# A change to a kernel

A Trainium2 kernel in raw Bass. Each change is traced through the code before it is run; then its result is given, and at the end why.

## The inputs

From the reference program:

~~~python
kernel_name = 'mk_flamingo_gated_d1_seqx_r4_356c52'
~~~

The reference program's inputs, by name, type and shape:

~~~text
x: float32 [32, 128, 512]
ctx_2048: float32 [32, 128, 512]
g_xattn: float32 [1]
g_ffn: float32 [1]
L0_xattn_q_w: float32 [512, 512]
L0_xattn_q_b: float32 [512]
L0_xattn_k_w: float32 [512, 512]
L0_xattn_k_b: float32 [512]
L0_xattn_v_w: float32 [512, 512]
L0_xattn_v_b: float32 [512]
L0_xattn_k_img_w: float32 [512, 512]
L0_xattn_k_img_b: float32 [512]
L0_xattn_v_img_w: float32 [512, 512]
L0_xattn_v_img_b: float32 [512]
L0_xattn_o_w: float32 [512, 512]
L0_xattn_o_b: float32 [512]
L0_xattn_norm_q_w: float32 [512]
L0_xattn_norm_k_w: float32 [512]
L0_xattn_norm_k_img_w: float32 [512]
L0_ffn_W_fc: float32 [2048, 512]
L0_ffn_W_proj: float32 [512, 2048]
~~~

## The kernel

This version passes the check below. Parts that the changes do not touch are left out, as marked.

~~~python
from contextlib import ExitStack
import concourse.bass as bass
from concourse import mybir
F32 = mybir.dt.float32
F16 = mybir.dt.float16
BF16 = mybir.dt.bfloat16
ALU = mybir.AluOpType
ACT = mybir.ActivationFunctionType
AX = mybir.AxisListType
RMAX = bass.bass_isa.ReduceOp.max
P = 128
LN_EPS = 1e-5
QK_EPS = 1e-6
FFN_EPS = 2.0 ** -23
TINY = 1e-30
GROUP = 64
# ... lines 17 to 22 stand in the diff
LOG_P_SCALE = 9.70406052783923
R_MAX = 181.0
def gated_cross_attention_kernel(nc, x, ctx_t, gains, wq_t, wk_t, wv_t, wo_t, q_b, k_b, o_b, norm_q, norm_k, v_b,
                                 w_fc_t, w_proj_t, out):
    NT = x.shape[0]
    D = x.shape[2]
    C = D // P
    HID = w_fc_t.shape[2]
    M = HID // P
    HD = 32
    H = D // HD
    J = 4
    NG = NT // J
    R = 2 * P
    UP = 4
    LAG = 4
    NU = HID * D // (P * 512)
    TERN = 8
    TD = 5
    TABS = 6
    TAHEAD = 4
    assert C == 4 and M == 4 * UP and H == 16 and NT % J == 0 and J * TERN == 2 * NU
    stack = ExitStack()
    with stack:
# ... lines 47 to 52 left out
        banks = [stack.enter_context(nc.psum_tensor(f"bank{i}", [P, 512], F32)) for i in range(8)]
        score_ps = banks[0:4]
        q_ps, k_ps, v_ps, o_ps = score_ps
        up_ps = banks[4]
        mix_ps = banks[5]
        tr_a, tr_b = banks[6:8]
        ident = sb("ident", [P, P])
        ident_b = sb("ident_b", [P, P], BF16)
# ... lines 61 to 65 left out
        w_hi = [sb(f"w{n}_hi", [P, C, D], F16) for n in "qkvo"]
        w_lo = [sb(f"w{n}_lo", [P, C, D], F16) for n in "qkvo"]
        w_top = sb("w_top", [P, 4])
        w_top_all = sb("w_top_all", [P, 4])
        w_step = sb("w_step", [P, 4])
        w_scale = sb("w_scale", [P, 4])
        w1 = sb("w1", [P, C, HID], BF16)
        w2 = sb("w2", [P, M, D], BF16)
        qb_sb = sb("qb_sb", [P, D])
        kb_sb = sb("kb_sb", [P, D])
        qk_norm = sb("qk_norm", [P, D])
        o_const = sb("o_const", [P, D])
        vb_col = sb("vb_col", [P, C])
# ... lines 79 to 92 left out
        tmp_c = sb("tmp_c", [P, 4])
        x_sb = [sb(f"x_sb{i}", [P, D]) for i in range(4)]
        ctx_sb = [sb(f"ctx_sb{i}", [P, D]) for i in range(2)]
# ... lines 96 to 99 left out
        xn = sb("xn", [P, D])
        xt_hi = sb("xt_hi", [P, D], F16)
        xt_lo = sb("xt_lo", [P, D], F16)
        ctx_part = sb("ctx_part", [P, 1], BF16)
        ctx_top = sb("ctx_top", [P, 1])
# ... lines 105 to 109 left out
        ct_hi = sb("ct_hi", [P, D], F16)
        ct_lo = sb("ct_lo", [P, D], F16)
        q_raw = sb("q_raw", [P, D])
        k_raw = sb("k_raw", [P, D])
        square_out = [sb(f"square_out{i}", [P, D], BF16) for i in range(2)]
# ... lines 115 to 120 left out
        qn = sb("qn", [P, D])
        kn = sb("kn", [P, D])
        qt_hi = sb("qt_hi", [P, D], F16)
        qt_lo = sb("qt_lo", [P, D], F16)
        kt_hi = sb("kt_hi", [P, D], F16)
        kt_lo = sb("kt_lo", [P, D], F16)
        v_hi = sb("v_hi", [P, D], F16)
        v_lo = sb("v_lo", [P, D], F16)
# ... lines 129 to 135 left out
        attn = sb("attn", [P, D])
        at_hi = sb("at_hi", [P, D], F16)
        at_lo = sb("at_lo", [P, D], F16)
        xb = sb("xb", [P, D])
        x1 = [sb(f"x1_{j}", [P, D]) for j in range(LAG)]
# ... lines 141 to 144 left out
        x1n = sb("x1n", [P, D])
        ft_hi = [sb(f"ft_hi{i}", [P, C, R], F16) for i in range(2)]
        ft_lo = [sb(f"ft_lo{i}", [P, C, R], F16) for i in range(2)]
# ... lines 148 to 154 left out
        out_sb = [sb(f"out_sb{i}", [P, D]) for i in range(2)]
        big = sb("big", [P, 4 * C * 512])
        stage = [big[:, s * 2048:(s + 1) * 2048] for s in range(4)]
# ... lines 158 to 162 left out
        vb_wide = x1[0][:, :].rearrange("p (c k) -> p c k", c=C)
        ob_in = x1[1]
# ... lines 165 to 168 left out
        stage_in = sems("stage_in", 4)
        w_top_part, w_top_spread, w_top_ready, w_scale_ready, w_hi_ready = (
            sem(n) for n in ("w_top_part", "w_top_spread", "w_top_ready", "w_scale_ready", "w_hi_ready"))
# ... lines 172 to 174 left out
        gain_ready, vb_ready, wov_done, setup_dve = (sem(n) for n in ("gain_ready", "vb_ready", "wov_done", "setup_dve"))
# ... lines 176 to 184 left out
        ln1_ready, ln1_rstd_ready, xn_ready, xt_done, xhi_ready, xlo_ready = (
            sem(n) for n in ("ln1_ready", "ln1_rstd_ready", "xn_ready", "xt_done", "xhi_ready", "xlo_ready"))
        ctx_part_ready, ctx_spread, ctx_top_ready, ctx_step_ready, ctx_scale_ready, chi_ready, clo_ready = (
            sem(n) for n in ("ctx_part_ready", "ctx_spread", "ctx_top_ready", "ctx_step_ready", "ctx_scale_ready",
                             "chi_ready", "clo_ready"))
        q_done, k_done, v_done, o_done = (sem(n) for n in ("q_done", "k_done", "v_done", "o_done"))
# ... lines 191 to 198 left out
        top_ready, bias_ready, exp_ready, pt_done, phi_ready, plo_ready, pv_done = (
            sem(n) for n in ("top_ready", "bias_ready", "exp_ready", "pt_done", "phi_ready", "plo_ready", "pv_done"))
# ... lines 201 to 229 left out
        def ternary_bank(n):
            return up_ps if n < NU else mix_ps
# ... lines 232 to 238 left out
        def _(sp):
# ... lines 240 to 244 left out
            def load_ternary(b):
# ... lines 246 to 253 left out
                sp.dma_start(stage[s], src).then_inc(stage_in[s], 16)
# ... lines 255 to 259 left out
            for s, w in enumerate((wq_t, wk_t, wv_t, wo_t)):
                sp.dma_start(stage[s], w).then_inc(stage_in[s], 16)
                if s == 1:
                    for dst, src in ((gain_in, gains), (qb_sb, q_b), (kb_sb, k_b), (qk_norm, norm_q), (nk_in, norm_k),
                                     (ob_in, o_b), (vb_col, v_b)):
# ... lines 265 to 293 left out
        def _(pe):
            def transpose4(dst, src, done):
                for c in range(C):
                    last = nc.tensor.transpose(dst[:, c * P:(c + 1) * P], src[:, c * P:(c + 1) * P], ident[:, :])
                last.then_inc(done, 1)
            def project(dst, hi, lo, w, done):
                for c in range(C):
                    col = slice(c * P, (c + 1) * P)
                    nc.tensor.matmul(dst[:, :], hi[:, col], w_hi[w][:, c, :], start=(c == 0), stop=False)
                    nc.tensor.matmul(dst[:, :], hi[:, col], w_lo[w][:, c, :], start=False, stop=False)
                    last = nc.tensor.matmul(dst[:, :], lo[:, col], w_hi[w][:, c, :], start=False, stop=(c == C - 1))
                last.then_inc(done, 1)
            def project_first(dst, hi, hi_ready, lo, lo_ready, w, done):
                pe.wait_ge(w_hi_ready, w + 1)
                for n, (rows, ready, weight) in enumerate(((hi, hi_ready, w_hi[w]), (lo, lo_ready, w_hi[w]),
                                                           (hi, w_lo_ready[w], w_lo[w]))):
                    pe.wait_ge(ready, 1)
                    for c in range(C):
                        last = nc.tensor.matmul(dst[:, :], rows[:, c * P:(c + 1) * P], weight[:, c, :],
                                                start=(n == 0 and c == 0), stop=(n == 2 and c == C - 1))
                last.then_inc(done, 1)
            def spread(dst, column, done, eye=ident):
                nc.tensor.matmul(dst[:, 0:P], column.to_broadcast([P, P]), eye[:, :], start=True, stop=True).then_inc(done, 1)
            def ffn_up(g, j, f, dst, banks=1):
# ... lines 318 to 322 left out
                for u in range(2):
                    m = 2 * n + u
                    half = slice(u * R, (u + 1) * R)
                    for c in range(C):
                        w = w1[:, c, m * P:(m + 1) * P]
                        nc.tensor.matmul(dst[:, half], w, ft_hi[i][:, c, :], start=(c == 0), stop=False)
                        last = nc.tensor.matmul(dst[:, half], w, ft_lo[i][:, c, :], start=False, stop=(c == C - 1))
                last.then_inc(up_done, 1)
            def ffn_down(g, j, p, dst, waits=1):
# ... lines 332 to 338 left out
                for m in range(4 * p, 4 * p + 4):
                    row = slice(m * R + j % 2 * P, m * R + j % 2 * P + P)
                    nc.tensor.matmul(dst[:, :], ht_hi[i][:, row], w2[:, m, :], start=(m == 0), stop=False)
                    last = nc.tensor.matmul(dst[:, :], ht_lo[i][:, row], w2[:, m, :], start=False, stop=(m == M - 1))
                    if p == 3 and m == M - 1:
                        last.then_inc(down_done, 1)
                    if sums and m % 2:
                        square_sum(m % 4 // 2).then_inc(hss_done, 1)
            def square_sum(i):
                return nc.tensor.matmul(up_ps[:, i:i + 1], hh_sum[:, i * P:(i + 1) * P], ones_col[:, :], start=True, stop=True)
# ... lines 349 to 352 left out
            def normed_rows(t, dst):
                pe.wait_ge(x1n_ready, t + 1)
                transpose4(dst, x1n, ft_done)
            def values_of(t, b):
                pe.wait_ge(plo_ready, 4 * t + b + 1)
                for u in range(4):
                    h = slice((4 * u + b) * HD, (4 * u + b + 1) * HD)
                    q = slice(u * P, (u + 1) * P)
                    nc.tensor.matmul(mix_ps[:, h], pt_hi[b % 2][:, q], v_hi[:, h], start=True, stop=False)
                    nc.tensor.matmul(mix_ps[:, h], pt_hi[b % 2][:, q], v_lo[:, h], start=False, stop=False)
                    last = nc.tensor.matmul(mix_ps[:, h], pt_lo[b % 2][:, q], v_hi[:, h], start=False, stop=True)
                last.then_inc(pv_done, 1)
            def probs_t(t, b):
                pe.wait_ge(exp_ready, 4 * t + b + 1)
                transpose4((tr_a, tr_b)[b % 2], p_sb[b], pt_done)
# ... lines 368 to 374 stand in the diff
                pe.wait_ge(w_top_part, s + 1)
                if s == 0:
                    pe.wait_ge(ctx_top_ready, 1)
                else:
                    pe.wait_ge(w_top_ready, s)
                spread(dst, w_top[:, s:s + 1], w_top_spread)
            def constant_row():
# ... lines 382 to 388 stand in the diff
                t = J * g + j
                more, first = not last_slot(t), isinstance(t, int) and t == 0
                pe.wait_ge(qn_ready, t + 1)
                if first:
                    pe.wait_ge(xlo_ready, 1)
                else:
                    pe.wait_ge(alo_ready, t)
                transpose4(tr_a, qn, qt_done)
# ... lines 397 to 405 stand in the diff
                    pe.wait_ge(fc_top_part, 1)
                    spread(up_ps, fc_top[:, :], fc_top_spread)
                    pe.wait_ge(fc_top_ready, 1)
                for n in units(t, 0, tern):
                    ternary(n)
                if more:
                    pe.wait_ge(xn_ready, t + 2)
                    pe.wait_ge(qlo_ready, t + 1)
                    transpose4(tr_a, xn, xt_done)
                pe.wait_ge(qlo_ready, t + 1)
                pe.wait_ge(klo_ready, t + 1)
                pe.wait_ge(qraw_ready, t + 1)
                pe.wait_ge(kraw_ready, t + 1)
                pe.wait_ge(vlo_ready, t + 1)
                need(pe, x1_ready, t)
                for u in range(4):
                    col = slice(u * P, (u + 1) * P)
                    for n, (q, k) in enumerate(((qt_hi, kt_hi), (qt_hi, kt_lo), (qt_lo, kt_hi))):
                        for b in range(4):
                            row = slice(b * HD, (b + 1) * HD)
                            last = nc.tensor.matmul(score_ps[b][:, col], q[row, col], k[row, col], start=(n == 0),
# ... lines 427 to 434 stand in the diff
                    if down:
# ... lines 436 to 441 stand in the diff
                    pe.wait_ge(xlo_ready, t + 2)
                probs_t(t, 0)
                for n in units(t, 4, tern and up):
                    ternary(n)
                for n in units(t, 4, tern and not up):
                    ternary(n)
                if up:
                    if tern:
                        pe.wait_ge(tern_ready, NU)
                    ffn_up(g, j, 0, up_ps)
                for n in units(t, 5, tern and up):
                    ternary(n)
                need(pe, flo_ready, t)
# ... lines 455 to 469 stand in the diff
                probs_t(t, 2)
                values_of(t, 1)
                for n in units(t, 5, tern and not up):
                    ternary(n)
                if up:
                    ffn_up(g, j, 1, up_ps)
                probs_t(t, 3)
                values_of(t, 2)
                if more:
                    pe.wait_ge(clo_ready, t + 2)
                    project(k_ps, ct_hi, ct_lo, 1, k_done)
                values_of(t, 3)
                for n in units(t, 6, tern and not up):
                    ternary(n)
                if up:
                    ffn_up(g, j, 2, up_ps)
                if not (isinstance(t, int) and t + 2 >= NT):
                    pe.wait_ge(ctx_part_ready, t + 3)
                    spread(tr_b, ctx_part[:, :], ctx_spread, ident_b)
                pe.wait_ge(attn_ready, t + 1)
                transpose4(tr_a, attn, at_done)
                if more:
                    project(v_ps, ct_hi, ct_lo, 2, v_done)
                for n in units(t, 7, tern and not up):
                    ternary(n)
                if up:
                    ffn_up(g, j, 3, up_ps)
            pe.wait_ge(consts_ready, 5)
            pe.wait_ge(ctx_part_ready, 1)
            spread(tr_b, ctx_part[:, :], ctx_spread, ident_b)
            pe.wait_ge(xn_ready, 1)
            transpose4(tr_a, xn, xt_done)
            spread_weight(0, tr_b)
            spread_weight(1, tr_b)
# ... lines 504 to 513 stand in the diff
            with pe.Fori(1, NG - 1) as g:
                for j in range(J):
                    slot(g, j, False, True, True)
            for j in range(J):
                slot(NG - 1, j, False, True, True)
            project_out(NT - 1)
            for p in range(4):
                ffn_down(NG, 0, p, mix_ps)
            pe.wait_ge(klo_ready, NT)
            normed_rows(NT - 1, tr_b)
            for p in range(4):
                ffn_down(NG, 1, p, tr_a)
            for j in range(2):
                for f in range(UP):
                    ffn_up(NG, j, f, score_ps[f], 4)
            pe.wait_ge(out_ready, NT - 3)
            for p in range(4):
                ffn_down(NG, 2, p, mix_ps, 4)
# ... lines 532 to 535 left out
        def _(act):
            def copy_hi(dst, src, done, scale=1.0):
                nc.scalar.activation(dst, src, ACT.Copy, scale=scale).then_inc(done, 1)
            def x_hi(t):
                act.wait_ge(xt_done, t + 1)
                need(act, q_done, t)
                copy_hi(xt_hi[:, :], tr_a[:, :], xhi_ready)
# ... lines 543 to 547 left out
            def square_sum(t, raw, raw_ready, n, total, done):
                act.wait_ge(raw_ready, t + 1)
                need(act, done, t)
                nc.scalar.activation(square_out[n][:, :], raw[:, :], ACT.Square,
                                     accum_out=total[:, :]).then_inc(done, 1)
# ... lines 553 to 577 left out
            def ternary(n):
# ... lines 579 to 581 left out
                if n % 4 == 0:
                    act.wait_ge(stage_in[s], 16 * loads)
                src = stage[s][:, (n % 4) * 512:(n % 4 + 1) * 512]
                need(act, gsum_done, n - TABS + 1)
                need(act, tmask_ready, n - TABS + 1)
                nc.scalar.activation(abs_w[n % TABS], src, ACT.Abs, scale=2.0).then_inc(abs_ready, 1)
                nc.scalar.activation(ternary_place(n), src, ACT.Sign).then_inc(sign_ready, 1)
            def normed_hi(t, j):
                act.wait_ge(ft_done, t + 1)
                nc.scalar.activation(ft_hi[j // 2][:, :, j % 2 * P:(j % 2 + 1) * P],
                                     tr_b[:, :].rearrange("p (c t) -> p c t", c=C), ACT.Copy).then_inc(fhi_ready, 1)
            def exps(t, b):
                act.wait_ge(bias_ready, 4 * t + b + 1)
                need(act, pt_done, 4 * t + b - 3)
                if b == 0:
                    need(act, pinv_ready, t)
                for u in range(4):
                    h = 4 * u + b
                    last = nc.scalar.activation(p_sb[b][:, u * P:(u + 1) * P], score_ps[b][:, u * P:(u + 1) * P],
                                                ACT.Exp, scale=exp_scale[:, :], bias=exp_bias[:, h:h + 1],
                                                accum_out=p_sum[:, h:h + 1])
                last.then_inc(exp_ready, 1)
            def probs_hi(t, b):
# ... lines 605 to 610 stand in the diff
                                     scale=w_scale[:, s:s + 1]).then_inc(w_hi_ready, 1)
            def slot(g, j, tern, up, down):
                t = J * g + j
                more, first = not last_slot(t), isinstance(t, int) and t == 0
                started = isinstance(t, int) and t == 2
                act.wait_ge(qt_done, t + 1)
                need(act, s_done, t)
                copy_hi(qt_hi[:, :], tr_a[:, :], qhi_ready)
                if up and not started:
                    squares(g, j - 1, 3)
                act.wait_ge(kt_done, t + 1)
                copy_hi(kt_hi[:, :], tr_b[:, :], khi_ready)
                if more and not first:
                    context_hi(t + 1, (j + 1) % 2)
                for n in units(t, 0, tern):
                    ternary(n + TAHEAD)
# ... lines 627 to 639 stand in the diff
                    ternary(n + TAHEAD)
                exps(t, 2)
                probs_hi(t, 0)
                exps(t, 3)
                for n in units(t, 3, tern):
                    ternary(n + TAHEAD)
                probs_hi(t, 1)
                if up:
                    if started:
                        act.wait_ge(ffn_consts, 1)
                    relu_hi(g, j, 0, up_ps)
                    squares(g, j, 0)
                for n in units(t, 4, tern):
                    ternary(n + TAHEAD)
                probs_hi(t, 2)
                if more:
                    square_sum(t + 1, q_raw, qraw_ready, 0, q_ss, qss_ready)
                if up:
                    relu_hi(g, j, 1, up_ps)
# ... lines 659 to 663 left out
                if more:
                    square_sum(t + 1, k_raw, kraw_ready, 1, k_ss, kss_ready)
                if up:
                    relu_hi(g, j, 2, up_ps)
# ... lines 668 to 671 left out
                copy_hi(at_hi[:, :], tr_a[:, :], ahi_ready)
                if up:
                    squares(g, j, 2)
                if more:
                    v_hi_of(t + 1)
                if up:
                    relu_hi(g, j, 3, up_ps)
                for n in units(t, 7, tern):
                    ternary(n + TAHEAD)
            for s in range(3):
                weight_hi(s)
                if s == 0:
                    x_hi(0)
                    act.wait_ge(small_in, 16 * 7)
                    nc.scalar.activation(gain[:, :], gain_in[:, :], ACT.Tanh).then_inc(gain_ready, 1)
# ... lines 687 to 692 stand in the diff
                    square_sum(0, k_raw, kraw_ready, 1, k_ss, kss_ready)
            v_hi_of(0)
            for j in range(J):
                slot(0, j, True, j >= 2, False)
            with act.Fori(1, NG - 1) as g:
                for j in range(J):
                    slot(g, j, False, True, True)
            for j in range(J):
                slot(NG - 1, j, False, True, True)
            squares(NG - 1, J - 1, 3)
            normed_hi(NT - 1, J - 1)
            for j in range(2):
                for f in range(UP):
                    relu_hi(NG, j, f, score_ps[f])
                    if j or f:
# ... lines 708 to 710 left out
        def _(dve):
# ... lines 712 to 714 left out
            def row_stats(src, raw, mv, pair, done, n):
                first = held(dve, 4 * n + 1)
                nc.vector.bn_stats(raw[:, :], src).then_inc(done, 1)
                dve.wait_ge(consts_ready, 5)
                dve.wait_ge(done, first)
                nc.vector.bn_aggr(mv[:, :], raw[:, :]).then_inc(done, 1)
                dve.wait_ge(done, 4 * n + 2)
                nc.vector.tensor_scalar(pair[:, 0:1], mv[:, 0:1], -1.0, None, ALU.mult).then_inc(done, 1)
                nc.vector.tensor_scalar(pair[:, 1:2], mv[:, 1:2], LN_EPS, X_SCALE ** -2, ALU.add,
                                        ALU.mult).then_inc(done, 1)
            def x_stats(t, b, times):
                dve.wait_ge(x_in[b], 16 * times)
                need(dve, xn_ready, t)
                row_stats(x_sb[b][:, :], ln1_raw, ln1_mv, ln1_in, ln1_ready, t)
            def context_max(t, par, times):
                dve.wait_ge(ctx_in[par], 16 * times)
# ... lines 731 to 740 stand in the diff
                dve.wait_ge(ctx_top_ready, t + 1)
                need(dve, chi_ready, t)
                need(dve, clo_ready, t)
                need(dve, kraw_ready, t)
                need(dve, x1_ready, t - 1)
                nc.vector.tensor_scalar(ctx_step[:, :], ctx_top[:, :], TINY, 1.0 / C_MAX, ALU.max,
                                        ALU.mult).then_inc(ctx_step_ready, 1)
                nc.vector.tensor_scalar(k_unscale[:, :], ctx_top[:, :], TINY, k_unscale0[:, :], ALU.max,
                                        ALU.mult).then_inc(ctx_step_ready, 1)
                if isinstance(t, int) and t == 0:
                    nc.vector.tensor_copy(ctx_top0[:, :], ctx_top[:, :]).then_inc(ctx_step_ready, 1)
                else:
                    output_scale(par, ctx_top).then_inc(ctx_step_ready, 1)
                dve.wait_ge(ctx_step_ready, 3 * t + 3)
                nc.vector.reciprocal(ctx_scale[:, :], ctx_step[:, :]).then_inc(ctx_scale_ready, 1)
            def x_lo(t):
                need(dve, q_done, t)
                sub_lo(xt_lo[:, :], tr_a[:, :], xt_hi[:, :], xhi_ready, t + 1, xlo_ready)
# ... lines 759 to 764 left out
            def q_out(t):
                dve.wait_ge(q_done, t + 1)
                need(dve, qn_ready, t)
                nc.vector.scalar_tensor_tensor(out=q_raw[:, :], in0=q_ps[:, :], scalar=q_unscale[:, :], in1=qb_sb[:, :],
                                               op0=ALU.mult, op1=ALU.add).then_inc(qraw_ready, 1)
            def k_out(t):
                dve.wait_ge(k_done, t + 1)
                need(dve, kn_ready, t)
                nc.vector.scalar_tensor_tensor(out=k_raw[:, :], in0=k_ps[:, :], scalar=k_unscale[:, :], in1=kb_sb[:, :],
                                               op0=ALU.mult, op1=ALU.add).then_inc(kraw_ready, 1)
# ... lines 775 to 798 left out
            def ffn_out(g, j, src):
# ... lines 800 to 802 left out
                nc.vector.scalar_tensor_tensor(out=out_sb[j % 2][:, :], in0=src[:, :], scalar=h_gain[:, j % 2:j % 2 + 1],
                                               in1=x1[j][:, :], op0=ALU.mult, op1=ALU.add).then_inc(out_ready, 1)
            def hidden_mean_square(g, j):
                n = pairs_before(g, j)
                dve.wait_ge(hss_done, 2 * n)
                nc.vector.tensor_scalar(h_ms[:, :], up_ps[:, 0:2], ms_scale[:, :], FFN_EPS, ALU.mult,
                                        ALU.add).then_inc(hms_ready, 1)
            def ternary(n):
                dve.wait_ge(gsum_done, n + 1)
                need(dve, tsigned_ready, n - TD + 1)
                if n < NU:
                    last = nc.vector.tensor_scalar(t_scale[n % TD], ternary_bank(n)[:, :], TERNARY_CLIP, None, ALU.max,
                                                   ALU.max, accum_out=scale_top[:, n:n + 1])
                else:
                    last = nc.vector.tensor_scalar(t_scale[n % TD], ternary_bank(n)[:, :], TERNARY_CLIP, None, ALU.max)
                last.then_inc(tscale_ready, 1)
# ... lines 819 to 821 left out
            def normed_lo(t, j):
                dve.wait_ge(fhi_ready, t + 1)
                col = slice(j % 2 * P, (j % 2 + 1) * P)
                nc.vector.tensor_tensor(ft_lo[j // 2][:, :, col], tr_b[:, :].rearrange("p (c t) -> p c t", c=C),
                                        ft_hi[j // 2][:, :, col], ALU.subtract).then_inc(flo_ready, 1)
            def score_top(t, b):
                if b == 0:
                    dve.wait_ge(s_done, t + 1)
                    need(dve, exp_ready, 4 * t)
                nc.vector.tensor_reduce(s_top[:, b:H:4], score_ps[b][:, :].rearrange("p (u k) -> p u k", k=P), AX.X,
                                        ALU.max).then_inc(top_ready, 1)
                dve.wait_ge(top_ready, 4 * t + b + 1)
                nc.vector.tensor_scalar(exp_bias[:, b:H:4], s_top[:, b:H:4], neg_exp_scale[:, :], LOG_P_SCALE, ALU.mult,
                                        ALU.add).then_inc(bias_ready, 1)
            def probs_lo(t, b):
                need(dve, pv_done, 4 * t + b - 1)
                sub_lo(pt_lo[b % 2][:, :], (tr_a, tr_b)[b % 2][:, :], pt_hi[b % 2][:, :], phi_ready, 4 * t + b + 1, plo_ready)
            def x1_out(t, j):
                dve.wait_ge(o_done, t + 1)
                dve.wait_ge(xb_ready, t + 1)
                nc.vector.scalar_tensor_tensor(out=x1[j][:, :], in0=o_ps[:, :], scalar=o_unscale[j % 2][:, :], in1=xb[:, :],
                                               op0=ALU.mult, op1=ALU.add).then_inc(x1_ready, 1)
# ... lines 844 to 847 left out
            def attention(t):
                dve.wait_ge(pv_done, 4 * t + 4)
                dve.wait_ge(pinv_ready, t + 1)
                need(dve, at_done, t)
                nc.vector.tensor_tensor(attn[:, :].rearrange("p (h d) -> p h d", d=HD),
                                        mix_ps[:, :].rearrange("p (h d) -> p h d", d=HD),
                                        p_inv[:, :].unsqueeze(2).to_broadcast([P, H, HD]), ALU.mult).then_inc(attn_ready, 1)
            step = [0]
            def chain(ins):
                step[0] += 1
                ins.then_inc(dve_step, 1)
                dve.wait_ge(dve_step, step[0])
            def weight_max(s):
                dve.wait_ge(stage_in[s], 16)
                nc.vector.tensor_reduce(w_top[:, s:s + 1], stage[s], AX.X, ALU.max,
                                        apply_absolute_value=True).then_inc(w_top_part, 1)
            def weight_scale(s, spread):
# ... lines 865 to 871 stand in the diff
            def weight_lo(s):
                dve.wait_ge(w_scale_ready, s + 1)
                dve.wait_ge(w_hi_ready, s + 1)
                nc.vector.scalar_tensor_tensor(out=w_lo[s][:, :, :].rearrange("p c n -> p (c n)"), in0=stage[s],
                                               scalar=w_scale[:, s:s + 1],
# ... lines 877 to 883 stand in the diff
                                              ALU.mult))
# ... lines 885 to 891 stand in the diff
                x_stats(t, j % 4, g + 1 + j // J)
                context_max(t, j % 2, 2 * g + 1 + j // 2)
            def ffn_scales():
                dve.wait_ge(fc_top_spread, 1)
                nc.vector.tensor_reduce(fc_top_all[:, :], up_ps[:, 0:P], AX.X, ALU.max).then_inc(fc_top_ready, 1)
                dve.wait_ge(fc_top_ready, 1)
                chain(nc.vector.tensor_scalar(tmp_c[:, 1:2], fc_top_all[:, :], D * X_SCALE / R_MAX, None, ALU.mult))
                chain(nc.vector.reciprocal(relu_scale[:, :], tmp_c[:, 1:2]))
                chain(nc.vector.tensor_scalar(tmp_c[:, 1:2], fc_top_all[:, :], D / R_MAX, None, ALU.mult))
                chain(nc.vector.tensor_tensor(h_unscale[:, :], tmp_c[:, 1:2], tmp_c[:, 1:2], ALU.mult))
                chain(nc.vector.tensor_tensor(tmp_c[:, 0:1], h_unscale[:, :], h_unscale[:, :], ALU.mult))
                chain(nc.vector.tensor_scalar(ms_scale[:, :], tmp_c[:, 0:1], 1.0 / HID, None, ALU.mult))
                nc.vector.tensor_tensor(out_gain[:, :], h_unscale[:, :], gain[:, 1:2], ALU.mult).then_inc(ffn_consts, 1)
            def slot(g, j, tern, up, down):
                t = J * g + j
                more, first = not last_slot(t), isinstance(t, int) and t == 0
                started = isinstance(t, int) and t == 2
                two_more = not (isinstance(t, int) and t + 2 >= NT)
                need(dve, s_done, t)
                sub_lo(qt_lo[:, :], tr_a[:, :], qt_hi[:, :], qhi_ready, t + 1, qlo_ready)
                if up and not started:
                    hidden_lo(g, j - 1, 3)
                if not first:
                    x1_out(t - 1, (j - 1) % J)
                sub_lo(kt_lo[:, :], tr_b[:, :], kt_hi[:, :], khi_ready, t + 1, klo_ready)
                if started:
                    ffn_scales()
# ... lines 919 to 927 stand in the diff
                    x1_stats(t - 1, (j - 1) % J)
                if more:
                    if not first:
                        context_lo(t + 1, (j + 1) % 2)
                        x_lo(t + 1)
                for b in range(4):
                    score_top(t, b)
                    for n in units(t, b, tern and b > 0):
                        ternary(n)
# ... lines 937 to 942 stand in the diff
                    ternary(n)
                if two_more and not tern:
                    next_stats(t + 2, g, j + 2)
                if not first:
                    normed_lo(t - 1, (j - 1) % J)
                if down:
                    ffn_out(g, j, mix_ps)
                probs_lo(t, 0)
                for n in units(t, 5, tern and up):
                    ternary(n)
                if two_more and tern and not up:
                    next_stats(t + 2, g, j + 2)
                for n in units(t, 4, tern and not up):
                    ternary(n)
                probs_lo(t, 1)
# ... lines 958 to 963 left out
                    ternary(n)
                if two_more and tern and up:
                    next_stats(t + 2, g, j + 2)
                if more:
                    q_out(t + 1)
                probs_lo(t, 2)
                for n in units(t, 5, tern and not up):
                    ternary(n)
                if up:
                    hidden(g, j, 1)
                probs_lo(t, 3)
                if up:
                    hidden_lo(g, j, 1)
                dve.wait_ge(exp_ready, 4 * t + 4)
                need(dve, attn_ready, t)
# ... lines 979 to 986 stand in the diff
                for n in units(t, 6, tern and not up):
                    ternary(n)
                if up:
                    hidden(g, j, 2)
                    hidden_lo(g, j, 2)
                if two_more:
                    context_top(t + 2)
                need(dve, o_done, t)
                sub_lo(at_lo[:, :], tr_a[:, :], at_hi[:, :], ahi_ready, t + 1, alo_ready)
                for n in units(t, 7, tern and not up):
                    ternary(n)
                if more:
                    v_lo_of(t + 1)
                if up:
                    hidden(g, j, 3)
                if isinstance(t, int) and t == 1:
                    dve.wait_ge(tscale_ready, NU)
                    nc.vector.tensor_reduce(fc_top[:, :], scale_top[:, :], AX.X, ALU.max).then_inc(fc_top_part, 1)
            nc.vector.memset(ones_col[:, :], 1.0).then_inc(consts_ready, 1)
            nc.vector.memset(minus_half[:, :], -0.5).then_inc(consts_ready, 1)
            chain(nc.vector.memset(group_mean[:, :], 0.0))
            for r in range(0, P, GROUP):
                nc.vector.memset(group_mean[r:r + GROUP, r:r + GROUP], 0.5 / GROUP).then_inc(consts_ready, 1)
            for i in range(2):
                nc.vector.memset(tmp_c[:, i:i + 1], 0.0).then_inc(out_free[i], 16)
            dve.wait_ge(consts_ready, 5)
            x_stats(0, 0, 1)
            context_max(0, 0, 1)
            context_top(0)
            weight_max(0)
            weight_scale(0, tr_b)
            weight_max(1)
            x_lo(0)
            weight_scale(1, tr_b)
            chain(nc.vector.tensor_scalar(k_unscale0[:, :], w_step[:, 1:2], 1.0 / C_MAX, None, ALU.mult))
            context_scale(0, 0)
            chain(nc.vector.tensor_scalar(q_unscale[:, :], w_step[:, 0:1], 1.0 / X_SCALE, None, ALU.mult))
            weight_lo(0)
# ... lines 1025 to 1030 stand in the diff
            weight_lo(2)
            k_out(0)
            dve.wait_ge(norms_ready, 1)
            chain(nc.vector.tensor_reduce(qk_top[:, :], qk_norm[:, :], AX.X, ALU.max, apply_absolute_value=True))
            chain(nc.vector.tensor_scalar(qk_top[:, :], qk_top[:, :], TINY, None, ALU.max))
            chain(nc.vector.reciprocal(qk_inv[:, :], qk_top[:, :]))
            chain(nc.vector.tensor_scalar(qk_norm[:, :], qk_norm[:, :], qk_inv[:, :], QK_SCALE, ALU.mult, ALU.mult))
            unit = float(HD) ** -0.5 / QK_SCALE ** 2
            chain(nc.vector.tensor_scalar(exp_scale[:, :], qk_top[:, :], unit, None, ALU.mult))
            chain(nc.vector.tensor_scalar(neg_exp_scale[:, :], qk_top[:, :], -unit, None, ALU.mult))
# ... lines 1041 to 1050 stand in the diff
            with dve.Fori(1, NG - 1) as g:
                for j in range(J):
                    slot(g, j, False, True, True)
            for j in range(J):
                slot(NG - 1, j, False, True, True)
            hidden_lo(NG - 1, J - 1, 3)
            x1_out(NT - 1, J - 1)
            x1_stats(NT - 1, J - 1)
            hidden_mean_square(NG, 0)
            ffn_out(NG, 0, mix_ps)
            normed_lo(NT - 1, J - 1)
            ffn_out(NG, 1, tr_a)
            for j in range(2):
                for f in range(UP):
                    hidden(NG, j, f)
                    hidden_lo(NG, j, f)
            hidden_mean_square(NG, 2)
            ffn_out(NG, 2, mix_ps)
            ffn_out(NG, 3, tr_a)
        @block.gpsimd
        def _(pool):
            def norm_rows(t, src, pair, pair_ready, rstd, rstd_ready, dst, done):
# ... lines 1073 to 1080 left out
                nc.gpsimd.tensor_scalar(dst, src, pair[:, 0:1], rstd[:, :], ALU.add, ALU.mult).then_inc(done, 1)
            def rms(t, ss, ss_ready, ms, ms_ready, scale, out_rms, done, used):
# ... lines 1083 to 1086 left out
                nc.gpsimd.tensor_scalar(ms[:, :], ss[:, :], scale ** -2 / D, QK_EPS * scale ** -2, ALU.mult,
                                        ALU.add).then_inc(ms_ready, 1)
# ... lines 1089 to 1102 left out
            def hidden_sum(g, j, f):
# ... lines 1104 to 1108 left out
                nc.gpsimd.tensor_tensor(hh_sum[:, :], hh_sum[:, :], hh_sb[f % 2][:, :], ALU.add).then_inc(hsum_ready, 1)
                if n == 2 * UP - 1:
                    pool.wait_ge(hsum_ready, 2 * UP * pairs_before(g, j) + n)
                    nc.gpsimd.tensor_tensor(hh_sum[:, 0:R], hh_sum[:, 0:R], hh_sum[:, R:2 * R], ALU.add).then_inc(hsum_ready, 1)
# ... lines 1113 to 1131 left out
            def rows_plus_constant(t, j):
                need(pool, x1_ready, t)
                nc.gpsimd.tensor_tensor(xb[:, :], x_sb[j][:, :], o_const[:, :], ALU.add).then_inc(xb_ready, 1)
            def slot(g, j, tern, up, down):
                t = J * g + j
                more, first = not last_slot(t), isinstance(t, int) and t == 0
# ... lines 1138 to 1140 left out
                if not first:
                    x1_norm(t - 1, (j - 1) % J)
                if not first:
# ... lines 1144 to 1158 left out
                if more:
# ... lines 1160 to 1162 left out
                if more:
                    k_rms_of(t + 1)
                if first:
                    pool.wait_ge(setup_dve, 1)
# ... lines 1167 to 1178 left out
            nc.gpsimd.tensor_scalar(ident_b[:, :], ident[:, :], 1.0, 1.0, ALU.mult, ALU.mult).then_inc(consts_ready, 1)
# ... lines 1180 to 1231 left out
~~~

## The check

Each version is built for the chip and then run in the instruction-level simulator with its race detector on. The run must end, and the outputs must be finite and agree with the reference within bounds. A version can fail by a data race, a semaphore race, a deadlock, NaN or inf, wrong values, a read of memory that it has not written, or a refusal by the build. The simulator fills memory that was never written with NaN and refuses most reads of bytes that still belong to an earlier tile.

## Change 1, to the kernel above

~~~diff
--- before.py
+++ after.py
@@ -17,6 +17,7 @@
 TERNARY_CLIP = 1.001171767711639404296875e-08
 X_SCALE = 2.0 ** 10
 W_MAX = 2.0 ** 10
+W_SUM = 2.0 ** 15
 C_MAX = 2.0 ** 14
 QK_SCALE = 2.0 ** 10
 V_SCALE = 2.0 ** -18
@@ -368,7 +369,6 @@
             def project_out(t):
                 if isinstance(t, int) and t == 0:
                     pe.wait_ge(w_lo_ready[3], 1)
-                    pe.wait_ge(setup_dve, 1)
                 pe.wait_ge(alo_ready, t + 1)
                 project(o_ps, at_hi, at_lo, 3, o_done)
             def spread_weight(s, dst):
@@ -382,7 +382,7 @@
                 pe.wait_ge(vb_ready, 1)
                 pe.wait_ge(stage_in[3], 16)
                 for c in range(C):
-                    last = nc.tensor.matmul(o_ps[:, :], vb_wide[:, c, :], stage[3][:, c * D:(c + 1) * D], start=(c == 0),
+                    last = nc.tensor.matmul(mix_ps[:, :], vb_wide[:, c, :], stage[3][:, c * D:(c + 1) * D], start=(c == 0),
                                             stop=(c == C - 1))
                 last.then_inc(wov_done, 1)
             def slot(g, j, tern, up, down):
@@ -397,9 +397,13 @@
                 if not first:
                     project_out(t - 1)
                 pe.wait_ge(kn_ready, t + 1)
-                if more:
+                if more and not first:
                     pe.wait_ge(ctx_top_ready, t + 2)
                 transpose4(tr_b, kn, kt_done)
+                if first:
+                    spread_weight(3, up_ps)
+                    pe.wait_ge(ctx_part_ready, 2)
+                    spread(up_ps[:, P:2 * P], ctx_part[:, :], ctx_spread, ident_b)
                 if down:
                     ffn_down(g, j, 0, mix_ps)
                 if tern and t == 2:
@@ -427,8 +431,8 @@
                                                     stop=(n == 2))
                 last.then_inc(s_done, 1)
                 if first:
-                    spread_weight(3, up_ps)
                     pe.wait_ge(w_top_ready, 4)
+                    pe.wait_ge(ctx_top_ready, 2)
                 if not tern:
                     normed_rows(t - 1, tr_b)
                 for p in range(1, 4):
@@ -436,6 +440,10 @@
                         ffn_down(g, j, p, mix_ps)
                     for n in units(t, p, tern):
                         ternary(n)
+                        if n == 0:
+                            pe.wait_ge(xlo_ready, 2)
+                            pe.wait_ge(exp_ready, 1)
+                            project(q_ps, xt_hi, xt_lo, 0, q_done)
                     if tern and not first and p == 1:
                         normed_rows(t - 1, tr_b)
                 if more:
@@ -455,15 +463,14 @@
                 probs_t(t, 1)
                 for n in units(t, 6, tern and up):
                     ternary(n)
-                if more:
+                if more and not first:
                     project(q_ps, xt_hi, xt_lo, 0, q_done)
                 for n in units(t, 7, tern and up):
                     ternary(n)
                 if down:
                     pe.wait_ge(out_ready, t - LAG + 1)
                 elif first:
-                    pe.wait_ge(exp_ready, 4)
-                    constant_row()
+                    pe.wait_ge(setup_dve, 1)
                 elif up:
                     pe.wait_ge(tscale_ready, TERN * t + TERN)
                 values_of(t, 0)
@@ -504,10 +511,9 @@
             project_first(q_ps, xt_hi, xhi_ready, xt_lo, xlo_ready, 0, q_done)
             spread_weight(2, tr_b)
             project_first(k_ps, ct_hi, chi_ready, ct_lo, clo_ready, 1, k_done)
+            constant_row()
             project_first(v_ps, ct_hi, chi_ready, ct_lo, clo_ready, 2, v_done)
             pe.wait_ge(w_top_ready, 3)
-            pe.wait_ge(ctx_part_ready, 2)
-            spread(tr_b, ctx_part[:, :], ctx_spread, ident_b)
             for j in range(J):
                 slot(0, j, True, j >= 2, False)
             pe.wait_ge(tern_ready, 2 * NU)
@@ -605,6 +611,10 @@
                 act.wait_ge(pt_done, 4 * t + b + 1)
                 need(act, pv_done, 4 * t + b - 1)
                 copy_hi(pt_hi[b % 2][:, :], (tr_a, tr_b)[b % 2][:, :], phi_ready)
+            def weight_sum(s):
+                act.wait_ge(stage_in[s], 16)
+                nc.scalar.activation(w_lo[s][:, :, :].rearrange("p c n -> p (c n)"), stage[s], ACT.Abs,
+                                     accum_out=w_top[:, s:s + 1]).then_inc(w_top_part, 1)
             def weight_hi(s):
                 act.wait_ge(w_scale_ready, s + 1)
                 nc.scalar.activation(w_hi[s][:, :, :].rearrange("p c n -> p (c n)"), stage[s], ACT.Identity,
@@ -627,13 +637,12 @@
                 if more:
                     x_hi(t + 1)
                 if first:
+                    weight_hi(3)
                     context_hi(1, 1)
                 exps(t, 0)
                 for n in units(t, 1, tern):
                     ternary(n + TAHEAD)
                 exps(t, 1)
-                if first:
-                    weight_hi(3)
                 if not first:
                     normed_hi(t - 1, (j - 1) % J)
                 for n in units(t, 2, tern):
@@ -687,6 +696,7 @@
                 if s == 1:
                     context_hi(0, 0)
             square_sum(0, q_raw, qraw_ready, 0, q_ss, qss_ready)
+            weight_sum(3)
             for n in range(TAHEAD):
                 ternary(n)
                 if n == 1:
@@ -731,10 +741,10 @@
                 need(dve, ctx_spread, t)
                 nc.vector.tensor_reduce(ctx_part[:, :], ctx_sb[par][:, :], AX.X, ALU.max,
                                         apply_absolute_value=True).then_inc(ctx_part_ready, 1)
-            def context_top(t):
+            def context_top(t, spread=tr_b):
                 dve.wait_ge(ctx_spread, t + 1)
                 need(dve, ctx_step_ready, 3 * t)
-                nc.vector.tensor_reduce(ctx_top[:, :], tr_b[:, 0:P], AX.X, ALU.max).then_inc(ctx_top_ready, 1)
+                nc.vector.tensor_reduce(ctx_top[:, :], spread[:, 0:P], AX.X, ALU.max).then_inc(ctx_top_ready, 1)
             def output_scale(par, top):
                 return nc.vector.tensor_scalar(o_unscale[par][:, :], top[:, :], TINY, o_unscale0[:, :], ALU.max, ALU.mult)
             def context_scale(t, par):
@@ -865,7 +875,7 @@
                 dve.wait_ge(w_top_spread, s + 1)
                 nc.vector.tensor_reduce(w_top_all[:, s:s + 1], spread[:, 0:P], AX.X, ALU.max).then_inc(w_top_ready, 1)
                 dve.wait_ge(w_top_ready, s + 1)
-                nc.vector.tensor_scalar(w_step[:, s:s + 1], w_top_all[:, s:s + 1], TINY, 1.0 / W_MAX, ALU.max,
+                nc.vector.tensor_scalar(w_step[:, s:s + 1], w_top_all[:, s:s + 1], TINY, 1.0 / (W_MAX if s < 3 else W_SUM), ALU.max,
                                         ALU.mult).then_inc(w_step_ready, 1)
                 dve.wait_ge(w_step_ready, s + 1)
                 nc.vector.reciprocal(w_scale[:, s:s + 1], w_step[:, s:s + 1]).then_inc(w_scale_ready, 1)
@@ -877,7 +887,6 @@
                                                in1=w_hi[s][:, :, :].rearrange("p c n -> p (c n)"), op0=ALU.mult,
                                                op1=ALU.subtract).then_inc(w_lo_ready[s], 1)
             def output_constants():
-                weight_scale(3, up_ps)
                 dve.wait_ge(gain_ready, 1)
                 chain(nc.vector.tensor_tensor(tmp_c[:, 0:1], w_step[:, 2:3], w_step[:, 3:4], ALU.mult))
                 chain(nc.vector.tensor_scalar(o_unscale0[:, :], tmp_c[:, 0:1], gain[:, 0:1], 1.0 / (V_SCALE * C_MAX), ALU.mult,
@@ -885,7 +894,7 @@
                 chain(output_scale(0, ctx_top0))
             def constant_row():
                 dve.wait_ge(wov_done, 1)
-                chain(nc.vector.tensor_tensor(o_const[:, :], o_ps[:, :], ob_in[:, :], ALU.add))
+                chain(nc.vector.tensor_tensor(o_const[:, :], mix_ps[:, :], ob_in[:, :], ALU.add))
                 chain(nc.vector.tensor_scalar(o_const[:, :], o_const[:, :], gain[:, 0:1], None, ALU.mult))
                 nc.vector.memset(tmp_c[:, 2:3], 0.0).then_inc(setup_dve, 1)
             def next_stats(t, g, j):
@@ -919,9 +928,10 @@
                 for n in units(t, 0, tern):
                     ternary(n)
                 if first:
-                    weight_max(3)
+                    weight_scale(3, up_ps)
                     x_lo(1)
-                    output_constants()
+                    constant_row()
+                    context_top(1, up_ps[:, P:2 * P])
                 if more:
                     context_scale(t + 1, (j + 1) % 2)
                 if not first:
@@ -937,6 +947,7 @@
                 if first:
                     context_lo(1, 1)
                     weight_lo(3)
+                    output_constants()
                 if down and j % 2 == 0:
                     hidden_mean_square(g, j)
                 for n in units(t, 4, tern and up):
@@ -979,8 +990,6 @@
                 nc.vector.reciprocal(p_inv[:, :], p_sum[:, :]).then_inc(pinv_ready, 1)
                 if more:
                     k_out(t + 1)
-                if first:
-                    constant_row()
                 attention(t)
                 if more:
                     k_norm(t + 1)
@@ -1025,6 +1034,8 @@
             context_lo(0, 0)
             weight_max(2)
             dve.wait_ge(small_in, 16 * 7)
+            chain(nc.vector.tensor_copy(vb_wide, vb_col[:, :].unsqueeze(2).to_broadcast([P, C, P])))
+            nc.vector.memset(tmp_c[:, 3:4], 0.0).then_inc(vb_ready, 1)
             q_out(0)
             weight_scale(2, tr_b)
             weight_lo(1)
@@ -1041,10 +1052,7 @@
             k_norm(0)
             x_stats(1, 1, 1)
             context_max(1, 1, 1)
-            context_top(1)
             v_lo_of(0)
-            chain(nc.vector.tensor_copy(vb_wide, vb_col[:, :].unsqueeze(2).to_broadcast([P, C, P])))
-            nc.vector.memset(tmp_c[:, 3:4], 0.0).then_inc(vb_ready, 1)
             for j in range(J):
                 slot(0, j, True, j >= 2, False)
             dve.wait_ge(tern_ready, 2 * NU)
~~~

### Trace

1. The hunks in order:
- New constant `W_SUM = 2**15`.
- PE `project_out(0)` loses its `setup_dve` wait.
- PE `constant_row` targets `mix_ps` (bank 5) instead of `o_ps` (bank 3).
- PE slot 0: the `ctx_top_ready` wait is skipped; `spread_weight(3, up_ps)` and the context spread into `up_ps[:, 128:256]` (bank 4) come after `transpose4(tr_b, kn)`.
- PE after `s_done`: waits `w_top_ready` 4 and `ctx_top_ready` 2.
- PE: `project(q_ps...)` for row tile 1 moves to just after `ternary(0)`.
- PE: `setup_dve` 1 replaces `exp_ready` 4 and the late `constant_row`.
- PE setup: `constant_row()` before the v projection; the context spread into `tr_b` is removed.
- ACT: new `weight_sum`, with `w_lo[3]` as scratch and `w_top[:, 3:4]` as sum; `weight_hi(3)` moves before `context_hi(1, 1)`; `weight_sum(3)` enters setup.
- DVE: `context_top` takes a bank; `weight_scale` uses `W_SUM` for s = 3; `output_constants` loses `weight_scale(3)` and moves after `weight_lo(3)`; `constant_row` reads `mix_ps` and moves earlier; `vb_wide` and `vb_ready` move earlier; `context_top(1)` moves into slot 0.

2. Is the sum a legal scale? Its maximum over partitions is at least the largest |w|, so |w|/step is at most 2^15, below the fp16 limit of 65504. Hi and lo parts keep a residual split. `w_step[:, 3:4]` carries the same factor into `o_unscale0`. ACTIVATE offers an accumulator output, and `w_top` is F32. The scale is sound.

3. Can `w_top_part` be met by the wrong engine? DVE adds 1 to 3 and ACT adds the fourth. ACT reaches `weight_sum(3)` only after `weight_hi(2)`, which did `act.wait_ge(w_scale_ready, s + 1)` with 3. That needs `w_top_spread` 3, hence `w_top_part` 3. The increments are ordered.

4. Is the scratch in `w_lo[3]` ordered with its real writer? `weight_lo(3)` waits `w_scale_ready` 4, which follows `w_top_spread` 4 and `w_top_part` 4, so the sum has ended. The first reader of `w_lo[3]`, `project_out(0)`, waits `w_lo_ready[3]`. Closed. The guard on reloading `stage[3]` is in left-out lines; nothing is concluded from it.

5. `constant_row` on PE waits `vb_ready` 1 and `stage_in[3]` 16. DVE issues `vb_ready` after `small_in` 112 and before `q_out(0)`, with no dependence on the v projection. `vb_wide` aliases `x1[0]`, first overwritten by `x1_out(0)` in slot 1. `ob_in` is `x1[1]`, overwritten in slot 2. DVE reads the product in `mix_ps` and `ob_in` in slot 0. Bank 5 is next written by `values_of(0, 0)`, after `pe.wait_ge(setup_dve, 1)`. Ternary units use bank 5 only from n = NU = 2048*512/65536 = 16. Ordered.

6. `constant_row` on DVE now precedes `dve.wait_ge(gain_ready, 1)`. Who orders its read of `gain[:, 0:1]`? The Tanh is issued on ACT in the s = 0 trip, before `weight_hi(1)`. `weight_lo(1)` waited `w_hi_ready` 2. ScalarE is a strict FIFO in the Trainium skill's PSUM page, but issue order alone is weaker than completion. PE's `project_first(k)` and DVE's progress also depend on several later ACT results. The same completion assumption carries `exps`, where only the last of four activations increments. No fault is established here.

7. Slot 0 on PE for deadlock: `w_top_part` 4 comes from ACT setup, `w_top_ready` 3 and `ctx_part_ready` 2 from DVE setup. DVE then gets `w_top_spread` 4, produces `w_scale_ready` 4, and ACT's `weight_hi(3)` runs after `x_hi(1)`. DVE's `x_lo(1)` needs `xhi_ready` 2, ahead of `weight_hi(3)` on ACT. `context_top(1)` has `ctx_spread` 2. The early q projection needs `xlo_ready` 2 and `exp_ready` 1, both reached without `q_done` 2. No cycle is seen.

8. Can DVE read bank 4 while PE writes it? PE does the weight spread (inc `w_top_spread` to 4), then the context spread into columns 128 to 255 of the same bank. DVE's `weight_scale(3, up_ps)` waits only `w_top_spread` 4, so no semaphore puts the context spread before that read. The PSUM page says two engines on one bank and quadrant collide even at disjoint columns. In time, DVE first waits `khi_ready` 1, which needs an ACT copy of the `kt_done` transposes, and `ctx_part_ready` 2 was set in DVE setup before the slot. PE therefore has a whole ACT copy and a DVE subtract in which to issue two small matmuls. An overlap is possible in principle and unlikely on the simulated schedule.

9. Now the moved `output_constants`. It is the printed writer of `o_unscale0`: `chain(nc.vector.tensor_scalar(o_unscale0[:, :], tmp_c[:, 0:1], ...` followed by `chain(output_scale(0, ctx_top0))`. Who reads `o_unscale0` first? DVE slot 0 after the change runs `weight_scale(3, up_ps)`, `x_lo(1)`, `constant_row()`, `context_top(1, up_ps[:, P:2 * P])`, then `if more: context_scale(t + 1, (j + 1) % 2)`, that is `context_scale(1, 1)`. Only later, after four `score_top` calls, `context_lo(1, 1)` and `weight_lo(3)`, comes `output_constants()`.

10. Inside `context_scale(1, 1)` the test `isinstance(t, int) and t == 0` is false for t = 1, so `output_scale(par, ctx_top)` runs. It computes `o_unscale[1] = max(ctx_top, TINY) * o_unscale0`. In setup, `context_scale(0, 0)` took the copy branch and neither read nor wrote `o_unscale0`. The printed DVE setup contains no other write of it, and the old order placed `output_constants` directly before this call. The operand is therefore memory never written at this read.

11. Does the value get repaired? `output_constants` later redoes only `output_scale(0, ctx_top0)`, index 0. `o_unscale[1]` is next rewritten by `context_scale(3, 1)` in slot 2, after `x1_out(1, 1)` has used `o_unscale[1]` in that same slot. The value is thus not repaired before `x1[1]` and the second row tile's output use it.

12. Ranking: the read of unwritten `o_unscale0` in slot 0 is in DVE program order and happens on every schedule. The bank 4 overlap comes slightly earlier in program order but rests on timing or on a strict detector. The forecast is failure at the never-written read of `o_unscale0`.

Verdict before the run: it reads memory that it has not written, or goes out of bounds (chance of passing: 4 in 100).

### Result

The version failed with a data race.

~~~text
PsumBankConflict: PSUM bank conflict (core 0): DVE READ(bank4) and the earlier PE WRITE(bank4) both use PSUM bank 4, partitions 0-31, and nothing orders them: the earlier instruction is PE instruction #58 and engine DVE is only synchronized with PE instructions through #57.
Prior Instruction I-298 :  PE Matmult wait:S[ctx_part_ready]>=2 out=[dt.float32@bank4_set+128:[[512, 128], [1, 128]]] in=[dt.bfloat16@ident_b_set:[[128, 128], [1, 128]], dt.bfloat16@ctx_part_set:[[1, 128], [0, 128]]] start_tensor_calc=True stop_tensor_calc=True tile_size=(128, 128) tile_position=(0, 0)  update:S[ctx_spread]++1
Current Instruction I-5784 : DVE TensorReduce wait:S[w_top_spread]>=4 out=[dt.float32@w_top_all_set+3:[[4, 128], [1, 1]]] in=[dt.float32@bank4_set:[[512, 128], [1, 128]]] op=AluOpType.max axis=AxisListType.X  update:S[w_top_ready]++1
~~~

## Trying a fix

Step 8 found it: I-5784 waits only `w_top_spread` 4, while PE #58, I-298, writes bank 4 and raises `ctx_spread`. A DVE wait for `ctx_spread` 2 must precede that read. Step 10's unwritten `o_unscale0` also needs `output_constants()` before `context_scale(1, 1)`.

~~~diff
--- before.py
+++ after.py
@@ -929,6 +929,8 @@
                     ternary(n)
                 if first:
+                    dve.wait_ge(ctx_spread, 2)
                     weight_scale(3, up_ps)
                     x_lo(1)
+                    output_constants()
                     constant_row()
                     context_top(1, up_ps[:, P:2 * P])
@@ -948,5 +950,4 @@
                     context_lo(1, 1)
                     weight_lo(3)
-                    output_constants()
                 if down and j % 2 == 0:
                     hidden_mean_square(g, j)
~~~

The new wait puts both bank 4 spreads before the first DVE read. PE reaches the second spread with only `ctx_part_ready` 2, set in DVE setup, so no cycle arises. `output_constants()` then has `w_step`, `gain` and `ctx_top0` and writes `o_unscale0` before its reader. What remains open is the left-out guard on `stage[3]` and the places of the early ternary units; both are likely sound. Chance of passing: 85 in 100.

The patched version passed the check.

The run confirms the patched order in the simulator; it was not run on a chip. The patch cures the race. The added wait orders the first read after the context spread. The patch also takes back the later place of `output_constants()`, and neither edit was run alone. Issuing the context spread first on PE would serve too. The forecast's "only `ctx_part_ready` 2" is false: `kn_ready` 1, `w_top_part` 4 and `w_top_ready` 3 are awaited too, though none of them depends on the new wait. Its remark that the `stage[3]` guard and the places of the early ternary units are likely sound guesses at left-out lines.

## Why change 1 failed

The Trainium skill's PSUM page gives the deciding rule: two engines need an order per bank and quadrant, disjoint columns included. Before change 1 the context spread went to `tr_b`, another bank, and PE issued it before the weight spread that DVE waits for. The change took away both the separate bank and that order.

A chip is exposed as well: the same page reports `PSUM_COLLISION` and mostly wrong reads when such accesses overlap. DVE's earlier wait on `khi_ready` makes an overlap improbable, but nothing forbids it.

The trace in hindsight. Step 8 found the exact pair and wrote that "no semaphore puts the context spread before that read", then set it aside as "possible in principle and unlikely on the simulated schedule". Step 12 repeated this as resting "on timing or on a strict detector". The check names a race detector, and two such accesses with nothing to order them fail it at any timing. `weight_scale(3, up_ps)` also precedes `context_scale` in DVE order, so the race had to be met before the fault ranked first.

Steps 9 and 10 describe a second fault that agrees with the printed order. The failing run stopped earlier, so it was never seen by itself. The patched version lacks it, because `output_constants()` now precedes `constant_row()` and `context_scale`.

To carry over. When a change packs a second matmul result into a bank and 32-partition quadrant whose first result another engine reads, check that the reader's wait covers the second write too, or that the second write waits for the read. A timing margin does not supply that order.
